# A change to a kernel

A Trainium2 kernel in raw Bass. Each change is traced through the code before it is run; then its result is given, and at the end why.

## The inputs

The reference program's inputs, by name, type and shape:

~~~text
L0_attn_x: float32 [4, 256, 512]
L0_attn_Wq: float32 [512, 512]
L0_attn_Wk: float32 [512, 128]
L0_attn_Wv: float32 [512, 128]
L0_attn_Wo: float32 [512, 512]
L0_ffn_w12: float32 [1024, 512]
L0_ffn_b12: float32 [1024]
L0_ffn_w3: float32 [512, 512]
L0_ffn_b3: float32 [512]
L0_c: float32 [4, 512]
L0_wmod: float32 [512, 3072]
~~~

## The kernel

This version passes the check below. Parts that the changes do not touch are left out, as marked.

~~~python
import numpy as np
from contextlib import ExitStack
import concourse.bass as bass
from concourse import mybir
B, S, D = 4, 256, 512
P = 128
DH = 16
NKV, G = 8, 4
KC = D // P
NT = S // P
M = 512
MC = M // P
NJ, NH = 4, 2
EPS = 1e-5
# ... lines 15 to 29 stand in the diff
        at(now, "max", b, 0)
# ... lines 31 to 60 stand in the diff
        at(prev, "down", b - 1, 1)
# ... lines 62 to 74 stand in the diff
SCHEDULE = make_schedule()
KINDS = {e[0] for e in SCHEDULE}
NTH = {e: sum(1 for f in SCHEDULE[:n] if f[0] == e[0]) for n, e in enumerate(SCHEDULE)}
# ... lines 78 to 84 stand in the diff
    with ctx:
        def sb(name, shape, dt=F32):
            return ctx.enter_context(nc.sbuf_tensor(name, shape, dt))
        def ps(name, shape, dt=F32):
            return ctx.enter_context(nc.psum_tensor(name, shape, dt))
        def sem(name):
            return ctx.enter_context(nc.semaphore(name))
        x_sb = sb("x_sb", [P, B, NT, D])
        wmod_sb = sb("wmod_sb", [P, 6, KC, D])
        wq_sb = sb("wq_sb", [P, KC, G, P])
        wk_sb = sb("wk_sb", [P, KC, P])
        wv_sb = sb("wv_sb", [P, KC, P])
        wo_sb = sb("wo_sb", [P, G, D])
        w12_sb = wmod_sb[:, 0:2].rearrange("p s k n -> p (s k n)").rearrange("p (k n) -> p k n", k=KC)
        w3_sb = wmod_sb[:, 2]
        gb3_sb = wmod_sb[:, 3]
# ... lines 101 to 111 stand in the diff
        modrow = sb("modrow", [64, 2, D])
        shift_sb = sb("shift_sb", [P, 2, KC, B])
# ... lines 114 to 120 stand in the diff
        rstd = sb("rstd", [P, NT])
        xn = sb("xn", [P, 2, NT, D])
# ... lines 123 to 138 stand in the diff
        gated = sb("gated", [P, 2, D])
        act_s = sb("act_s", [P, 2, S])
        a_t = sb("a_t", [P, MC, S])
        gate_dram = nc.dram_tensor("gate_dram", (2, B, D), F32, kind="Internal").ap()
        sc_ps = ps("sc_ps", [P, NJ, 512])
# ... lines 144 to 155 stand in the diff
        silu_step = sem("silu_step")
        gen_full = [sem("gen_full0"), sem("gen_full1")]
        mod_row = sem("mod_row")
        mod_ready = sem("mod_ready")
        gate_step = sem("gate_step")
        gb3_ready = sem("gb3_ready")
        bn_done = sem("bn_done")
        mv_ready = sem("mv_ready")
        rstd_step = sem("rstd_step")
        xn_ready = sem("xn_ready")
# ... lines 166 to 176 stand in the diff
        mt_ready = sem("mt_ready")
        st_full = sem("st_full")
        exp_done = sem("exp_done")
        mask_done = sem("mask_done")
        pv_done = sem("pv_done")
        rsum_ready = sem("rsum_ready")
        o_ready = sem("o_ready")
        gated_ready = sem("gated_ready")
        x2_ready = sem("x2_ready")
        x2b_ready = sem("x2b_ready")
# ... lines 187 to 194 left out
        def read_out(entry):
            kind, n = entry[0], NTH[entry]
            if kind == "mods":
                return (mod_row, entry[1] + 1) if entry[1] < 2 else (gate_step, 4)
            if kind == "modt":
                return mod_ready, 2 * (n + 1)
            if kind == "tr":
                return h_ready[entry[1] - 1], KC * entry[2] + 2 * (entry[3] + 1)
            if kind == "qk":
                return (raw_ready, n + 1) if entry[2] < 2 else (v_ready, NH * (entry[1] + 1))
            if kind == "mt":
                return mt_ready, n + 1
# ... lines 207 to 212 stand in the diff
        @block.sync
        def _(sp):
            sp.dma_start(c_sb[:], c_t).then_inc(got["c"], 16)
            sp.dma_start(x_sb[:, 0], x[0]).then_inc(got_x[0], 16)
            sp.dma_start(wmod_sb[:, 0:2], wmod[:, 0:2]).then_inc(got_mod[0], 16)
            sp.dma_start(ident_sb[:], ident).then_inc(got["ident"], 16)
            sp.dma_start(wq_sb[:], wq).then_inc(got["wq"], 16)
# ... lines 220 to 229 stand in the diff
            sp.dma_start(x_sb[:, 2], x[2]).then_inc(got_x[2], 16)
            sp.dma_start(x_sb[:, 3], x[3]).then_inc(got_x[3], 16)
# ... lines 232 to 272 stand in the diff
                    if n:
                        pool.wait_ge(xn_ready, NT * n)
                    nc.gpsimd.tensor_scalar(rstd[:].unsqueeze(2), mv[:, n % 2, :, 1:2], EPS, None, ALU.add).then_inc(rstd_step, 1)
# ... lines 276 to 319 stand in the diff
                    n = NTH[e]
                    if MASKED[u]:
                        pool.wait_ge(exp_done, 2 * (n + 1))
                        v = probs[:, n % 3].rearrange("p j (g q) -> p (j g) q", q=P)
                        nc.gpsimd.affine_select(out=v, in_=v, compare_op=ALU.is_ge, fill=0.0, base=0,
                                                pattern=[[0, NJ * G], [1, P]], channel_multiplier=-1).then_inc(mask_done, 1)
                elif e[0] == "wo":
                    _, b, qt = e
                    pool.wait_ge(gated_ready, ngated(e) + 1)
                    nc.gpsimd.tensor_tensor(x_sb[:, b, qt], gated[:, ngated(e) % 2], x_sb[:, b, qt], ALU.add).then_inc(x2_ready, 1)
                elif e[0] == "down":
                    _, b, t = e
                    n = NTH[e]
                    pool.wait_ge(gated_ready, ngated(e) + 1)
                    pool.wait_ge(x2b_ready, NT * (b + 1))
                    nc.gpsimd.tensor_tensor(x_sb[:, b, t], gated[:, ngated(e) % 2], x_sb[:, b, t], ALU.add).then_inc(out_ready, 1)
        @block.scalar
        def _(act):
            act.wait_ge(got["c"], 16)
            nc.scalar.activation(c_exp[:], c_sb[:], ACT.Exp, scale=-1.0).then_inc(silu_exp, 1)
            for e in SCHEDULE:
                if e[0] in GEN_KINDS:
                    bank, full, n2 = gen(e)
                if e[0] == "mods" and e[1] < 2:
                    act.wait_ge(full, n2 + 1)
                    nc.scalar.copy(modrow[:, e[1]], bank[0:64, :]).then_inc(mod_row, 1)
# ... lines 346 to 371 stand in the diff
                    if n >= 3:
                        act.wait_ge(pv_done, n - 2)
                    for j in range(0, NJ, 2):
                        nc.scalar.activation(probs[:, n % 3, j:j + 2], sc_ps[:, j:j + 2], ACT.Exp,
                                             scale=DH ** -0.5).then_inc(exp_done, 1)
                elif e[0] == "up":
                    _, b, mc = e
                    n = NTH[e]
                    act.wait_ge(full, n2 + 1)
                    act.wait_ge(got["b12"], 16)
                    if n >= 2:
                        act.wait_ge(a_ready, n - 1)
                    nc.scalar.activation(act_s[:, n % 2], bank[:, 0:S], ACT.Silu, bias=b12_sb[:, mc:mc + 1]).then_inc(act_ready, 1)
        @block.vector
        def _(dve):
            dve.wait_ge(silu_exp, 1)
            dve.wait_ge(zeroed, 1)
            nc.vector.tensor_scalar(c_exp[:], c_exp[:], 1.0, None, ALU.add).then_inc(silu_step, 1)
# ... lines 390 to 394 left out
            for e in SCHEDULE:
                if e[0] in GEN_KINDS:
                    bank, full, n2 = gen(e)
                if e[0] == "modt":
# ... lines 399 to 402 left out
                    nc.vector.tensor_scalar(scale_sb[:, i], v[:, :, 32:32 + B], 1.0, None, ALU.add).then_inc(mod_ready, 1)
                elif e == ("mods", 2, 0):
                    dve.wait_ge(full, n2 + 1)
                    nc.vector.tensor_scalar(g_sign[:], bank[0:64, :], 0.0, 2.0, ALU.is_ge, ALU.mult).then_inc(gate_step, 1)
                    nc.vector.tensor_scalar(g_rows[:], bank[0:64, :], -1.0, GATE_MIN, ALU.mult, ALU.max).then_inc(gate_step, 1)
                    dve.wait_ge(gate_step, 2)
                    nc.vector.tensor_tensor(g_rows[:], bank[0:64, :], g_rows[:], ALU.max).then_inc(gate_step, 1)
                    dve.wait_ge(gate_step, 3)
                    nc.vector.scalar_tensor_tensor(g_rows[:], g_sign[:], -1.0, g_rows[:], ALU.add, ALU.mult).then_inc(gate_step, 1)
                elif e[0] == "ln":
                    _, which, b = e
                    n = NTH[e]
                    if which == 1:
                        dve.wait_ge(got_x[b], 16)
                    else:
                        dve.wait_ge(x2_ready, NT * (b + 1))
                    if n:
                        dve.wait_ge(mv_ready, NT * n)
# ... lines 421 to 430 stand in the diff
                    dve.wait_ge(mod_ready, 2 * which)
                    if which == 1 and b >= 1:
                        dve.wait_ge(v_ready, 2 * b)
                    if which == 2 and b >= 1:
                        dve.wait_ge(a_ready, MC * b)
                    for k in range(2):
                        c = 2 * pair + k
                        ins = nc.vector.tensor_scalar(h_t[which - 1][:, c], bank[:, k * S:(k + 1) * S],
                                                      scale_sb[:, which - 1, c, b:b + 1], shift_sb[:, which - 1, c, b:b + 1],
# ... lines 440 to 482 stand in the diff
                    dve.wait_ge(pv_done, NU * b + (2 if qt == 0 else NU))
                    if n:
                        dve.wait_ge(o_ready, n)
                    nc.vector.reciprocal(rsum[:], sum_ps[:]).then_inc(rsum_ready, 1)
                    dve.wait_ge(rsum_ready, n + 1)
                    if n >= 2:
                        dve.wait_ge(gated_ready, ngated(("wo", *divmod(n - 2, NT))) + 1)
                    nc.vector.tensor_tensor(o_sb[:, n % 2], ot_ps[:], rsum[:], ALU.mult).then_inc(o_ready, 1)
                elif e[0] in ("wo", "down"):
                    _, b, t = e
# ... lines 493 to 505 stand in the diff
                    dve.wait_ge(act_ready, n + 1)
                    if b >= 1:
                        dve.wait_ge(gated_ready, ngated(("down", b - 1, NT - 1)) + 1)
                    nc.vector.scalar_tensor_tensor(a_t[:, mc], bank[:, S:2 * S], b12_sb[:, MC + mc:MC + mc + 1], act_s[:, n % 2],
                                                   ALU.add, ALU.mult).then_inc(a_ready, 1)
        @block.tensor
        def _(pe):
            for e in SCHEDULE:
                if e[0] in GEN_KINDS:
                    bank, full, n2 = gen(e)
                    if n2:
                        pe.wait_ge(*read_out(GEN_ORDER[GEN[e] - 2]))
                if e[0] == "mods":
# ... lines 519 to 521 left out
                    for k in range(KC):
                        for s in range(2):
                            last = nc.tensor.matmul(bank[32 * s:32 * s + 32, :], c_silu[:, k], wmod_sb[:, 2 * i + s, k],
                                                    start=(k == 0), stop=(k == KC - 1), skip_group_check=True)
                    last.then_inc(full, 1)
                elif e[0] == "modt":
                    i = e[1]
                    pe.wait_ge(mod_row, i + 1)
                    pe.wait_ge(got["ident"], 16)
                    for c in range(KC):
                        last = nc.tensor.transpose(bank[:, c * 64:(c + 1) * 64], modrow[:, i, c * P:(c + 1) * P], ident_sb[0:64, 0:64])
# ... lines 533 to 539 stand in the diff
                        for t in range(NT):
                            last = nc.tensor.transpose(bank[:, k * S + t * P:k * S + (t + 1) * P],
                                                       xn[:, n % 2, t, c * P:(c + 1) * P], ident_sb[:])
                    last.then_inc(full, 1)
                elif e[0] == "qk":
                    _, b, i = e
                    pe.wait_ge(h_ready[0], KC * (b + 1))
                    h1 = h_t[0]
                    if i < 2:
                        pe.wait_ge(got["wq"], 16)
                        for g in (2 * i, 2 * i + 1):
                            for k in range(KC):
                                last = nc.tensor.matmul(bank[:, (g % 2) * S:(g % 2 + 1) * S], wq_sb[:, k, g], h1[:, k],
                                                        start=(k == 0), stop=(k == KC - 1))
                    else:
                        pe.wait_ge(got["wk"], 16)
                        pe.wait_ge(got["wv"], 16)
                        for k in range(KC):
                            nc.tensor.matmul(bank[:, 0:S], wk_sb[:, k], h1[:, k], start=(k == 0), stop=(k == KC - 1))
                        for t in range(NT):
                            for k in range(KC):
                                last = nc.tensor.matmul(bank[:, S + t * P:S + (t + 1) * P], h1[:, k, t * P:(t + 1) * P],
                                                        wv_sb[:, k], start=(k == 0), stop=(k == KC - 1))
                    last.then_inc(full, 1)
# ... lines 564 to 615 stand in the diff
                    n = NTH[e]
                    qt, h, kt = UNITS[u]
                    pe.wait_ge(exp_done, 2 * (n + 1))
                    if MASKED[u]:
                        pe.wait_ge(mask_done, nmasked(b, u))
                    first, final = h == 0 and kt == 0, h == NH - 1 and kt == qt
                    if first:
                        pe.wait_ge(v_ready, 2 * (b + 1))
                        pe.wait_ge(zeroed, 7)
                        if NT * b + qt:
                            pe.wait_ge(o_ready, NT * b + qt)
                    for j in range(NJ):
                        r = slice(32 * j, 32 * j + 32)
                        nc.tensor.matmul(ot_ps[r, :], v_pad[:, b % 2, kt, h, j], probs[:, n % 3, j], start=first, stop=final,
                                         skip_group_check=True)
                    for j in range(NJ):
                        r = slice(32 * j, 32 * j + 32)
                        last = nc.tensor.matmul(sum_ps[r, :], ones_pad[:, h], probs[:, n % 3, j], start=first, stop=final,
                                                skip_group_check=True)
                    last.then_inc(pv_done, 1)
                elif e[0] == "wo":
                    _, b, qt = e
# ... lines 638 to 640 left out
                    for g in range(G):
                        last = nc.tensor.matmul(bank[:], o_sb[:, n % 2, g * P:(g + 1) * P], wo_sb[:, g], start=(g == 0), stop=(g == G - 1))
                    last.then_inc(full, 1)
                elif e[0] == "up":
                    _, b, mc = e
                    pe.wait_ge(h_ready[1], KC * (b + 1))
                    pe.wait_ge(got["w12"], 16)
                    for s in range(2):
                        col = s * M + mc * P
                        for k in range(KC):
                            last = nc.tensor.matmul(bank[:, s * S:(s + 1) * S], w12_sb[:, k, col:col + P], h_t[1][:, k],
                                                    start=(k == 0), stop=(k == KC - 1))
                    last.then_inc(full, 1)
                elif e[0] == "down":
                    _, b, t = e
                    pe.wait_ge(a_ready, MC * (b + 1))
                    pe.wait_ge(got["w3"], 16)
                    for mc in range(MC):
                        last = nc.tensor.matmul(bank[:], a_t[:, mc, t * P:(t + 1) * P], w3_sb[:, mc], start=(mc == 0), stop=(mc == MC - 1))
                    last.then_inc(full, 1)
def constants():
    f = np.float32
# ... lines 663 to 680 stand in the diff
    from concourse.bass_utils import run_bass_kernel_spmd
    def rows(a):
        a = np.asarray(a)
        return a.reshape(a.shape[0] // P, P, *a.shape[1:]).swapaxes(0, 1)
    arrays = {
# ... lines 686 to 693 stand in the diff
        "w3": rows(np.asarray(L0_ffn_w3).T),
        "b12": np.asarray(L0_ffn_b12).reshape(2 * MC, P).T,
        "b3": np.asarray(L0_ffn_b3).reshape(D),
        **constants(),
    }
    arrays = {k: np.ascontiguousarray(v) for k, v in arrays.items()}
    nc = bacc.Bacc("TRN2", target_bir_lowering=False, num_devices=1)
    aps = {k: nc.dram_tensor(f"in_{k}", v.shape, mybir.dt.from_np(v.dtype), kind="ExternalInput").ap() for k, v in arrays.items()}
    out = nc.dram_tensor("out", (B, NT, P, D), mybir.dt.float32, kind="ExternalOutput").ap()
    build(nc, out=out, **aps)
    r = run_bass_kernel_spmd(nc, [{f"in_{k}": v for k, v in arrays.items()}], core_ids=[0])
    return r.results[0]["out"].reshape(B, S, D)
~~~

## The check

Each version is built for the chip and then run in the instruction-level simulator with its race detector on. The run must end, and the outputs must be finite and agree with the reference within bounds. A version can fail by a data race, a semaphore race, a deadlock, NaN or inf, wrong values, a read of memory that it has not written, or a refusal by the build. The simulator fills memory that was never written with NaN and refuses most reads of bytes that still belong to an earlier tile. The race detector takes semaphore waits and drains, with what follows from them, as order. Queue order serves between TensorE's matmuls and transposes, except in the row-tile case below; on another engine it does not order a compute instruction's write after an earlier compute instruction's read, whatever the distance. It also counts as data races, when nothing orders them, two engines on one PSUM bank and 32-partition quadrant, reads included; two matmuls from different row tiles of one tiling mode into one bank and quadrant; and two Pool instructions in which different Q7 cores both read or both write the same 16 partitions, the cores being counted from each operand's start partition. A wait on an engine's compute instruction covers its earlier compute instructions. Most reads of SBUF or PSUM bytes last written under another tensor's name are refused, padding included.

## Change 1, to the kernel above

~~~diff
--- before.py
+++ after.py
@@ -15,15 +15,24 @@
 NEG = -3.0e38
 GATE_MIN = 0.25
 NPIECE = 3
+NV = NKV
+QW = G * S
+PAIRS = [(0, 0), (0, 1), (1, 0), (1, 1), (0, 2), (2, 0)]
+PR = DH * len(PAIRS)
+SR = PR + NPIECE
+MSTEPS = [(0, 0), (0, 1), (1, 0), (1, 1), (1, 2), (1, 3)]
+NM = len(MSTEPS)
 UNITS = [(qt, h, kt) for qt in range(NT) for h in range(NH) for kt in range(qt + 1)]
 NU = len(UNITS)
 MASKED = [qt == kt for qt, h, kt in UNITS]
 def make_schedule():
-    s = [("mods", 0, 0), ("ln", 1, 0), ("modt", 0, 0), ("tr", 1, 0, 0), ("tr", 1, 0, 1)]
-    s += [("qk", 0, i) for i in range(3)]
-    s += [("ln", 1, 1), ("tr", 1, 1, 0), ("tr", 1, 1, 1)]
+    s = [("mods", 0, 0), ("ln", 1, 0), ("xn", 1, 0), ("modt", 0, 0), ("tr", 1, 0, 0), ("tr", 1, 0, 1)]
+    s += [("ln", 1, 1), ("xn", 1, 1)]
+    for i in range(3):
+        s += [("qk", 0, i), ("rot", 0, i), ("split", 0, i), ("low", 0, i)]
+    s += [("tr", 1, 1, 0), ("tr", 1, 1, 1)]
     for b in range(B + 1):
-        now, prev, nxt = b < B, b >= 1, b + 1 < B
+        now, prev, nxt, nxt2 = b < B, b >= 1, b + 1 < B, b + 2 < B
         def at(ok, *stage):
             if ok:
                 s.append(stage)
@@ -31,30 +40,38 @@
         at(prev, "wo", b - 1, 1)
         at(prev, "ln", 2, b - 1)
         at(now, "max", b, 1)
-        at(nxt, "qk", b + 1, 0)
-        at(now, "max", b, 2)
-        at(nxt, "qk", b + 1, 1)
-        at(now, "max", b, 3)
-        at(nxt, "qk", b + 1, 2)
         at(b == 0, "mods", 1, 0)
         at(b == 0, "modt", 1, 0)
         at(b == 0, "mods", 2, 0)
-        at(now, "max", b, 4)
+        at(nxt, "qk", b + 1, 0)
         at(now, "mt", b, 0)
+        at(now, "max", b, 2)
+        at(nxt, "rot", b + 1, 0)
+        at(nxt, "qk", b + 1, 1)
+        at(prev, "xn", 2, b - 1)
+        at(now, "max", b, 3)
+        at(nxt, "split", b + 1, 0)
+        at(nxt, "rot", b + 1, 1)
         at(prev, "tr", 2, b - 1, 0)
         at(prev, "tr", 2, b - 1, 1)
+        at(now, "max", b, 4)
+        at(nxt, "low", b + 1, 0)
+        at(nxt, "split", b + 1, 1)
+        at(nxt, "qk", b + 1, 2)
+        at(prev, "up", b - 1, 0)
+        at(prev, "up", b - 1, 1)
         at(now, "max", b, 5)
-        at(prev, "up", b - 1, 0)
-        at(now, "max", b, 6)
-        at(prev, "up", b - 1, 1)
-        at(now, "max", b, 7)
+        at(nxt, "low", b + 1, 1)
+        at(nxt, "rot", b + 1, 2)
         at(prev, "up", b - 1, 2)
         at(prev, "up", b - 1, 3)
+        at(now, "mt", b, 1)
         at(now, "st", b, 0)
-        at(now, "mt", b, 1)
+        at(nxt, "split", b + 1, 2)
+        at(prev, "down", b - 1, 0)
         at(now, "st", b, 1)
+        at(nxt, "low", b + 1, 2)
         at(now, "pv", b, 0)
-        at(prev, "down", b - 1, 0)
         at(now, "st", b, 2)
         at(now, "pv", b, 1)
         at(now, "norm", b, 0)
@@ -62,13 +79,14 @@
         at(now, "st", b, 3)
         at(now, "wo", b, 0)
         at(now, "pv", b, 2)
-        at(b + 2 < B, "ln", 1, b + 2)
+        at(nxt2, "ln", 1, b + 2)
         at(now, "st", b, 4)
         at(now, "pv", b, 3)
-        at(b + 2 < B, "tr", 1, b + 2, 0)
+        at(nxt2, "xn", 1, b + 2)
+        at(nxt2, "tr", 1, b + 2, 0)
         at(now, "st", b, 5)
         at(now, "pv", b, 4)
-        at(b + 2 < B, "tr", 1, b + 2, 1)
+        at(nxt2, "tr", 1, b + 2, 1)
         at(now, "pv", b, 5)
         at(now, "norm", b, 1)
     return s
@@ -78,7 +96,7 @@
 GEN_KINDS = ("mods", "modt", "tr", "qk", "mt", "wo", "up", "down")
 GEN_ORDER = [e for e in SCHEDULE if e[0] in GEN_KINDS]
 GEN = {e: n for n, e in enumerate(GEN_ORDER)}
-def build(nc, x, c_t, wmod, wq, wk, wv, wo, w12, w3, b12, b3, rope, half_cols, ident, ident16, mask16, sel16, out):
+def build(nc, x, c_t, wmod, wq, wk, wv, wo, w12, w3, b12, b3, rope, ident, ident16, mask16, out):
     F32, BF16 = mybir.dt.float32, mybir.dt.bfloat16
     ALU, ACT, AX = mybir.AluOpType, mybir.ActivationFunctionType, mybir.AxisListType
     ctx = ExitStack()
@@ -101,11 +119,9 @@
         b12_sb = sb("b12_sb", [P, 2 * MC])
         b3_sb = sb("b3_sb", [P, D])
         rope_sb = sb("rope_sb", [P, 2, S])
-        half_sb = sb("half_sb", [P, NH])
         ident_sb = sb("ident_sb", [P, P])
         ident16_sb = sb("ident16_sb", [P, P], BF16)
         mask16_sb = sb("mask16_sb", [P, P], BF16)
-        sel16_sb = sb("sel16_sb", [P, NH, P], BF16)
         c_sb = sb("c_sb", [P, KC, B])
         c_exp = sb("c_exp", [P, KC, B])
         c_silu = sb("c_silu", [P, KC, 32])
@@ -114,7 +130,7 @@
         scale_sb = sb("scale_sb", [P, 2, KC, B])
         g_sign = sb("g_sign", [64, D])
         g_rows = sb("g_rows", [64, D])
-        gate_sb = sb("gate_sb", [P, 2, B, D])
+        gate_sb = sb("gate_sb", [P, 2, 2, D])
         eps_half = sb("eps_half", [P, NT])
         st6 = sb("st6", [P, NT, 6])
         mv = sb("mv", [P, 2, NT, 2])
@@ -123,16 +139,17 @@
         h_t = [sb("h1_t", [P, KC, S]), sb("h2_t", [P, KC, S])]
         raw = sb("raw", [P, 2, 2 * S])
         shuf = sb("shuf", [P, 2, 2 * S])
-        rcos = sb("rcos", [P, 2, 2 * S])
-        krot = sb("krot", [P, S])
-        q_rot = sb("q_rot", [P, 2, G, S])
-        k_pad = sb("k_pad", [P, 2, NH, S])
+        pieces = sb("pieces", [P, 2, 3, 2 * S], BF16)
+        q_st0 = sb("q_st0", [P, NV * QW], BF16)
+        q_st1 = wmod_sb[:, 4:6].rearrange("p s k n -> p (s k n)").bitcast(BF16)
+        q_st = [q.rearrange("p (v g s) -> p v g s", v=NV, g=G) for q in (q_st0[:], q_st1)]
+        k_st = sb("k_st", [P, 2, NV, S], BF16)
         v_pad = sb("v_pad", [P, 2, NT, NH, NJ, 32])
         ones_pad = sb("ones_pad", [P, NH, 32])
-        mx = sb("mx", [P, NT, G, 2 * NJ])
-        mres = sb("mres", [P, 2, G, 2 * NJ])
-        m3 = sb("m3", [P, NT, G, P], BF16)
-        m_t = sb("m_t", [P, NT, G * P], BF16)
+        mx = sb("mx", [P, NT, NV * G])
+        mres = sb("mres", [P, 2, NV * G])
+        m3 = sb("m3", [P, NT, NPIECE, NV * G], BF16)
+        m_t = sb("m_t", [NPIECE * NV * G, NT, P], BF16)
         probs = sb("probs", [P, 3, NJ, G * P])
         rsum = sb("rsum", [P, G * P])
         o_sb = sb("o_sb", [P, 2, G * P])
@@ -144,12 +161,14 @@
         ot_ps = ps("ot_ps", [P, 512])
         sum_ps = ps("sum_ps", [P, 512])
         gen_ps = [ps("gen0_ps", [P, 512]), ps("gen1_ps", [P, 512])]
-        loads = ["c", "ident", "rope", "half", "bf", "wq", "wk", "wv", "wo", "w12", "w3", "b12", "b3"]
+        loads = ["c", "ident", "rope", "bf", "wq", "wk", "wv", "wo", "w12", "w3", "b12", "b3"]
         got = {k: sem(f"got_{k}") for k in loads}
         got_x = [sem(f"got_x{b}") for b in range(B)]
         got_mod = [sem(f"got_mod{i}") for i in range(3)]
         gate_stored = sem("gate_stored")
-        got_gate = sem("got_gate")
+        got_gate = [sem("got_gate0"), sem("got_gate1")]
+        stacked_in = [[sem(f"stacked{k}_{i}") for i in range(3)] for k in range(2)]
+        m_stacked = [sem("m_stacked0"), sem("m_stacked1")]
         stored = sem("stored")
         zeroed = sem("zeroed")
         silu_exp = sem("silu_exp")
@@ -166,11 +185,13 @@
         h_ready = [sem("h1_ready"), sem("h2_ready")]
         raw_ready = sem("raw_ready")
         v_ready = sem("v_ready")
-        shuf_ready = sem("shuf_ready")
         rsin_ready = sem("rsin_ready")
         rcos_ready = sem("rcos_ready")
         rot_ready = sem("rot_ready")
-        qk_ready = sem("qk_ready")
+        high_ready = sem("high_ready")
+        rest_ready = sem("rest_ready")
+        mid_ready = sem("mid_ready")
+        low_ready = sem("low_ready")
         max_full = sem("max_full")
         max_done = sem("max_done")
         piece = sem("piece")
@@ -207,6 +228,8 @@
             if kind == "up":
                 return a_ready, n + 1
             return gated_ready, ngated(entry) + 1
+        def stacked(b, i):
+            return stacked_in[b % 2][i], 16 * len(PAIRS) * (b // 2 + 1)
         def nmasked(b, u):
             return b * sum(MASKED) + sum(MASKED[:u + 1])
         block = ctx.enter_context(nc.Block())
@@ -220,10 +243,8 @@
             sp.dma_start(wk_sb[:], wk).then_inc(got["wk"], 16)
             sp.dma_start(wv_sb[:], wv).then_inc(got["wv"], 16)
             sp.dma_start(rope_sb[:], rope).then_inc(got["rope"], 16)
-            sp.dma_start(half_sb[:], half_cols).then_inc(got["half"], 16)
             sp.dma_start(ident16_sb[:], ident16).then_inc(got["bf"], 16)
             sp.dma_start(mask16_sb[:], mask16).then_inc(got["bf"], 16)
-            sp.dma_start(sel16_sb[:], sel16).then_inc(got["bf"], 16)
             sp.dma_start(x_sb[:, 1], x[1]).then_inc(got_x[1], 16)
             sp.dma_start(wmod_sb[:, 2:4], wmod[:, 2:4]).then_inc(got_mod[1], 16)
             sp.dma_start(wmod_sb[:, 4:6], wmod[:, 4:6]).then_inc(got_mod[2], 16)
@@ -232,41 +253,66 @@
             sp.dma_start(wo_sb[:], wo).then_inc(got["wo"], 16)
             sp.dma_start(b3_sb[:], b3.partition_broadcast(P)).then_inc(got["b3"], 16)
             sp.dma_start(b12_sb[:], b12).then_inc(got["b12"], 16)
-            sp.wait_ge(mod_row, 1)
-            sp.dma_start(w12_sb, w12).then_inc(got["w12"], 16)
-            sp.wait_ge(mod_row, 2)
-            sp.dma_start(w3_sb, w3).then_inc(got["w3"], 16)
-            sp.wait_ge(gate_step, 4)
-            for s in range(2):
-                sp.dma_start(gate_dram[s], g_rows[32 * s:32 * s + B, :]).then_inc(gate_stored, 16)
-            sp.wait_ge(gate_stored, 32)
-            sp.dma_start(gate_sb[:].rearrange("p s b n -> p (s b n)"),
-                         gate_dram.rearrange("s b n -> (s b n)").partition_broadcast(P)).then_inc(got_gate, 16)
+            def load_gates(b):
+                sp.dma_start(gate_sb[:, b % 2], gate_dram[:, b].partition_broadcast(P)).then_inc(got_gate[b % 2], 16)
             for e in SCHEDULE:
-                if e[0] == "down":
+                n = NTH[e]
+                if e == ("modt", 0, 0):
+                    sp.wait_ge(mod_row, 1)
+                    sp.dma_start(w12_sb, w12).then_inc(got["w12"], 16)
+                elif e == ("modt", 1, 0):
+                    sp.wait_ge(mod_row, 2)
+                    sp.dma_start(w3_sb, w3).then_inc(got["w3"], 16)
+                elif e == ("mods", 2, 0):
+                    sp.wait_ge(gate_step, 4)
+                    for s in range(2):
+                        sp.dma_start(gate_dram[s], g_rows[32 * s:32 * s + B, :]).then_inc(gate_stored, 16)
+                    sp.wait_ge(gate_stored, 32)
+                    load_gates(0)
+                    load_gates(1)
+                elif e[0] == "low":
+                    _, b, i = e
+                    sp.wait_ge(mid_ready, n + 1)
+                    sp.wait_ge(low_ready, n + 1)
+                    if b >= 2:
+                        sp.wait_ge(st_full, NU * (b - 1))
+                    if b == 1:
+                        sp.wait_ge(gate_step, 4)
+                    for slot, (pq, pk) in enumerate(PAIRS):
+                        rows = slice(DH * slot, DH * slot + DH)
+                        if i < 2:
+                            dst, piece_n, w = q_st[b % 2][rows, :, 2 * i:2 * i + 2, :].rearrange("d v g s -> d v (g s)"), pq, 2 * S
+                        else:
+                            dst, piece_n, w = k_st[rows, b % 2], pk, S
+                        sp.dma_start(dst, pieces[:, n % 2, piece_n, 0:w]).then_inc(stacked_in[b % 2][i], 16)
+                elif e[0] == "mt":
+                    _, b, qt = e
+                    sp.wait_ge(mt_ready, n + 1)
+                    if b >= 2:
+                        sp.wait_ge(st_full, NU * (b - 1))
+                    sp.dma_start(q_st[b % 2][PR:SR, :, :, qt * P:(qt + 1) * P].rearrange("t v g s -> t (v g) s"),
+                                 m_t[:, qt]).then_inc(m_stacked[qt], 16)
+                elif e[0] == "down":
                     _, b, t = e
-                    n = NTH[e]
                     sp.wait_ge(out_ready, n + 1)
                     sp.dma_start(out[b, t], x_sb[:, b, t]).then_inc(stored, 16)
+                    if t == NT - 1 and b + 2 < B:
+                        load_gates(b + 2)
             sp.wait_ge(stored, 16 * B * NT)
         @block.gpsimd
         def _(pool):
             nc.gpsimd.memset(c_silu[:], 0.0).then_inc(zeroed, 1)
             nc.gpsimd.memset(eps_half[:], -0.5).then_inc(zeroed, 1)
             nc.gpsimd.memset(v_pad[:], 0.0).then_inc(zeroed, 1)
-            nc.gpsimd.memset(m3[:], 0.0).then_inc(zeroed, 1)
+            pool.wait_ge(zeroed, 3)
+            nc.gpsimd.memset(k_st[PR:SR], 1.0).then_inc(zeroed, 1)
+            pool.wait_ge(zeroed, 4)
             nc.gpsimd.memset(ones_pad[:], 0.0).then_inc(zeroed, 1)
             pool.wait_ge(zeroed, 5)
             for h in range(NH):
                 nc.gpsimd.memset(ones_pad[:, h, 16 * h:16 * h + 16], 1.0).then_inc(zeroed, 1)
             for e in SCHEDULE:
-                if e == ("mods", 2, 0):
-                    pool.wait_ge(got_gate, 16)
-                    pool.wait_ge(got["b3"], 16)
-                    pool.wait_ge(mod_row, 2)
-                    for b in range(B):
-                        nc.gpsimd.tensor_tensor(gb3_sb[:, b], gate_sb[:, 1, b], b3_sb[:], ALU.mult).then_inc(gb3_ready, 1)
-                elif e[0] == "ln":
+                if e[0] == "ln":
                     _, which, b = e
                     n = NTH[e]
                     pool.wait_ge(mv_ready, NT * (n + 1))
@@ -276,44 +322,42 @@
                     pool.wait_ge(rstd_step, 2 * n + 1)
                     nc.gpsimd.tensor_tensor(rstd[:], rstd[:], eps_half[:], ALU.pow).then_inc(rstd_step, 1)
                     pool.wait_ge(rstd_step, 2 * n + 2)
-                    if n >= 2:
-                        w0, b0 = next(f[1:] for f in SCHEDULE if f[0] == "ln" and NTH[f] == n - 2)
-                        pool.wait_ge(h_ready[w0 - 1], KC * (b0 + 1))
+                elif e[0] == "xn" and e[1] == 2:
+                    b = e[2]
+                    pool.wait_ge(got_gate[b % 2], 16 * (b // 2 + 1))
+                    pool.wait_ge(got["b3"], 16)
+                    pool.wait_ge(mod_row, 2)
+                    nc.gpsimd.tensor_tensor(gb3_sb[:, b], gate_sb[:, b % 2, 1], b3_sb[:], ALU.mult).then_inc(gb3_ready, 1)
+                    pool.wait_ge(gb3_ready, b + 1)
+                    pool.wait_ge(xn_ready, NT * (NTH[e] + 1))
                     for t in range(NT):
-                        nc.gpsimd.tensor_scalar(xn[:, n % 2, t], x_sb[:, b, t], mv[:, n % 2, t, 0:1], rstd[:, t:t + 1],
-                                                ALU.subtract, ALU.mult).then_inc(xn_ready, 1)
-                    if which == 2:
-                        pool.wait_ge(gb3_ready, b + 1)
-                        pool.wait_ge(xn_ready, NT * (n + 1))
-                        for t in range(NT):
-                            nc.gpsimd.tensor_tensor(x_sb[:, b, t], x_sb[:, b, t], gb3_sb[:, b], ALU.add).then_inc(x2b_ready, 1)
+                        nc.gpsimd.tensor_tensor(x_sb[:, b, t], x_sb[:, b, t], gb3_sb[:, b], ALU.add).then_inc(x2b_ready, 1)
                 elif e[0] == "qk":
-                    _, b, i = e
-                    n = NTH[e]
-                    w = 2 * S if i < 2 else S
-                    pool.wait_ge(raw_ready, n + 1)
+                    n = NTH[e]
+                    w = 2 * S if e[2] < 2 else S
+                    pool.wait_ge(rsin_ready, 2 * n + 2)
                     pool.wait_ge(got["rope"], 16)
-                    if n >= 2:
-                        pool.wait_ge(rot_ready, n - 1)
-                    nc.gpsimd.tensor_tensor(
-                        rcos[:, n % 2, 0:w].rearrange("p (g s) -> p g s", s=S),
-                        raw[:, n % 2, 0:w].rearrange("p (g s) -> p g s", s=S),
-                        rope_sb[:, 0:1, :].to_broadcast([P, w // S, S]), ALU.mult).then_inc(rcos_ready, 1)
+                    v = raw[:, n % 2, 0:w].rearrange("p (g s) -> p g s", s=S)
+                    nc.gpsimd.tensor_tensor(v, v, rope_sb[:, 0:1, :].to_broadcast([P, w // S, S]), ALU.mult).then_inc(rcos_ready, 1)
+                elif e[0] == "low":
+                    n = NTH[e]
+                    w = 2 * S if e[2] < 2 else S
+                    pool.wait_ge(mid_ready, n + 1)
+                    nc.gpsimd.tensor_tensor(pieces[:, n % 2, 2, 0:w], shuf[:, n % 2, 0:w], pieces[:, n % 2, 1, 0:w],
+                                            ALU.subtract).then_inc(low_ready, 1)
                 elif e[0] == "mt":
                     _, b, qt = e
                     n = NTH[e]
-                    pool.wait_ge(max_done, 2 * G * b + G * (qt + 1))
+                    pool.wait_ge(max_done, NM * b + (2 if qt == 0 else NM))
                     if b >= 1:
                         pool.wait_ge(mt_ready, n - 1)
-                    slot = m3[:, qt].rearrange("p g (j r) -> p g j r", r=32)
-                    rest = mx[:, qt].rearrange("p g (j h) -> p g j h", h=NH)
+                    rest = mx[:, qt]
                     for k in range(NPIECE):
                         if k:
-                            nxt = mres[:, k - 1].rearrange("p g (j h) -> p g j h", h=NH)
-                            nc.gpsimd.tensor_tensor(nxt, rest, slot[:, :, :, k - 1:k + 3:3], ALU.add).then_inc(piece, 1)
+                            nc.gpsimd.tensor_tensor(mres[:, k - 1], rest, m3[:, qt, k - 1], ALU.add).then_inc(piece, 1)
                             pool.wait_ge(piece, 5 * n + 2 * k)
-                            rest = nxt
-                        nc.gpsimd.tensor_scalar(slot[:, :, :, k:k + 4:3], rest, -1.0, None, ALU.mult).then_inc(piece, 1)
+                            rest = mres[:, k - 1]
+                        nc.gpsimd.tensor_scalar(m3[:, qt, k], rest, -1.0, None, ALU.mult).then_inc(piece, 1)
                         pool.wait_ge(piece, 5 * n + 2 * k + 1)
                 elif e[0] == "st":
                     _, b, u = e
@@ -346,26 +390,36 @@
                 elif e[0] == "qk":
                     _, b, i = e
                     n = NTH[e]
+                    w = 2 * S if i < 2 else S
                     act.wait_ge(full, n2 + 1)
                     if n >= 2:
-                        act.wait_ge(shuf_ready, n - 1)
-                        act.wait_ge(rcos_ready, n - 1)
-                    if i < 2:
-                        nc.scalar.copy(raw[:, n % 2], bank[:]).then_inc(raw_ready, 1)
-                    else:
-                        nc.scalar.copy(raw[:, n % 2, 0:S], bank[:, 0:S]).then_inc(raw_ready, 1)
+                        act.wait_ge(rest_ready, n - 1)
+                    nc.scalar.copy(raw[:, n % 2, 0:w], bank[:, 0:w]).then_inc(raw_ready, 1)
+                    if i == 2:
                         if b >= 2:
                             act.wait_ge(pv_done, NU * (b - 1))
                         act.wait_ge(zeroed, 3)
                         for h in range(NH):
                             src = bank[:, S:2 * S].rearrange("p (t h j d) -> p t h j d", t=NT, h=NH, j=NJ)
                             nc.scalar.copy(v_pad[:, b % 2, :, h, :, 16 * h:16 * h + 16], src[:, :, h]).then_inc(v_ready, 1)
+                elif e[0] == "rot":
+                    n = NTH[e]
+                    w = 2 * S if e[2] < 2 else S
+                    act.wait_ge(rot_ready, n + 1)
+                    if n >= 2:
+                        act.wait_ge(*stacked(*divmod(n - 2, 3)))
+                    nc.scalar.copy(pieces[:, n % 2, 0, 0:w], raw[:, n % 2, 0:w]).then_inc(high_ready, 1)
+                elif e[0] == "split":
+                    n = NTH[e]
+                    w = 2 * S if e[2] < 2 else S
+                    act.wait_ge(rest_ready, n + 1)
+                    nc.scalar.copy(pieces[:, n % 2, 1, 0:w], shuf[:, n % 2, 0:w]).then_inc(mid_ready, 1)
                 elif e[0] == "mt":
                     _, b, qt = e
                     act.wait_ge(full, n2 + 1)
                     if b >= 1:
-                        act.wait_ge(st_full, NU * (b - 1) + (2 if qt == 0 else NU))
-                    nc.scalar.copy(m_t[:, qt], bank[:].bitcast(BF16)[:, 0:G * P]).then_inc(mt_ready, 1)
+                        act.wait_ge(m_stacked[qt], 16 * b)
+                    nc.scalar.copy(m_t[:, qt], bank[0:NPIECE * NV * G, :].bitcast(BF16)[:, 0:P]).then_inc(mt_ready, 1)
                 elif e[0] == "st":
                     n = NTH[e]
                     act.wait_ge(st_full, n + 1)
@@ -421,10 +475,15 @@
                     for t in range(NT):
                         nc.vector.bn_stats(st6[:, t], x_sb[:, b, t]).then_inc(bn_done, 1)
                     dve.wait_ge(bn_done, NT * (n + 1))
-                    if n >= 2:
-                        dve.wait_ge(xn_ready, NT * (n - 1))
                     for t in range(NT):
                         nc.vector.bn_aggr(mv[:, n % 2, t], st6[:, t]).then_inc(mv_ready, 1)
+                elif e[0] == "xn":
+                    _, which, b = e
+                    n = NTH[e]
+                    dve.wait_ge(rstd_step, 2 * n + 2)
+                    for t in range(NT):
+                        nc.vector.tensor_scalar(xn[:, n % 2, t], x_sb[:, b, t], mv[:, n % 2, t, 0:1], rstd[:, t:t + 1],
+                                                ALU.subtract, ALU.mult).then_inc(xn_ready, 1)
                 elif e[0] == "tr":
                     _, which, b, pair = e
                     dve.wait_ge(full, n2 + 1)
@@ -440,43 +499,42 @@
                                                       ALU.mult, ALU.add)
                         ins.then_inc(h_ready[which - 1], 1)
                 elif e[0] == "qk":
-                    _, b, i = e
-                    n = NTH[e]
-                    w = 2 * S if i < 2 else S
+                    n = NTH[e]
+                    w = 2 * S if e[2] < 2 else S
                     dve.wait_ge(raw_ready, n + 1)
                     dve.wait_ge(got["rope"], 16)
                     if n >= 2:
-                        dve.wait_ge(rot_ready, n - 1)
-                    nc.vector.stream_shuffle(shuf[:, n % 2, 0:w], raw[:, n % 2, 0:w],
-                                             [16 * (r // 16) + (r % 16 + 8) % 16 for r in range(32)]).then_inc(shuf_ready, 1)
-                    dve.wait_ge(shuf_ready, n + 1)
-                    v = shuf[:, n % 2, 0:w].rearrange("p (g s) -> p g s", s=S)
-                    nc.vector.tensor_tensor(v, v, rope_sb[:, 1:2, :].to_broadcast([P, w // S, S]), ALU.mult).then_inc(rsin_ready, 1)
-                    dve.wait_ge(rsin_ready, n + 1)
+                        dve.wait_ge(low_ready, n - 1)
+                    for lo in (0, P // 2):
+                        src, dst = slice(lo, lo + P // 2), slice(P // 2 - lo, P - lo)
+                        nc.vector.tensor_tensor(shuf[dst, n % 2, 0:w].rearrange("p (g s) -> p g s", s=S),
+                                                raw[src, n % 2, 0:w].rearrange("p (g s) -> p g s", s=S),
+                                                rope_sb[src, 1:2, :].to_broadcast([P // 2, w // S, S]), ALU.mult).then_inc(rsin_ready, 1)
+                elif e[0] == "rot":
+                    n = NTH[e]
+                    w = 2 * S if e[2] < 2 else S
+                    dve.wait_ge(rsin_ready, 2 * n + 2)
                     dve.wait_ge(rcos_ready, n + 1)
-                    if b >= 2:
-                        dve.wait_ge(st_full, NU * (b - 1))
-                    if i < 2:
-                        nc.vector.tensor_tensor(q_rot[:, b % 2, 2 * i:2 * i + 2], v, rcos[:, n % 2].rearrange("p (g s) -> p g s", s=S),
-                                                ALU.add).then_inc(rot_ready, 1)
-                    else:
-                        if b:
-                            dve.wait_ge(qk_ready, NH * b)
-                        nc.vector.tensor_tensor(krot[:], shuf[:, n % 2, 0:S], rcos[:, n % 2, 0:S], ALU.add).then_inc(rot_ready, 1)
-                        dve.wait_ge(rot_ready, n + 1)
-                        dve.wait_ge(got["half"], 16)
-                        for h in range(NH):
-                            nc.vector.tensor_scalar(k_pad[:, b % 2, h], krot[:], half_sb[:, h:h + 1], None, ALU.mult).then_inc(qk_ready, 1)
+                    nc.vector.tensor_tensor(raw[:, n % 2, 0:w], raw[:, n % 2, 0:w], shuf[:, n % 2, 0:w], ALU.add).then_inc(rot_ready, 1)
+                elif e[0] == "split":
+                    n = NTH[e]
+                    w = 2 * S if e[2] < 2 else S
+                    dve.wait_ge(high_ready, n + 1)
+                    dve.wait_ge(rot_ready, n + 1)
+                    nc.vector.tensor_tensor(shuf[:, n % 2, 0:w], raw[:, n % 2, 0:w], pieces[:, n % 2, 0, 0:w],
+                                            ALU.subtract).then_inc(rest_ready, 1)
                 elif e[0] == "max":
                     _, b, s = e
                     n = NTH[e]
-                    qt, g = divmod(s, G)
+                    qt, part = MSTEPS[s]
                     kw = (qt + 1) * P
+                    heads = NJ * 512 // kw
                     dve.wait_ge(max_full, n + 1)
-                    if b >= 1 and g == 0:
+                    if b >= 1 and part == 0:
                         dve.wait_ge(piece, 5 * (NT * (b - 1) + qt + 1))
-                    nc.vector.reduce_max(mx[:, qt, g].rearrange("p (j h) -> p j h", h=NH),
-                                         sc_ps[:, :, 0:2 * kw].rearrange("p j (h k) -> p j h k", h=NH), AX.X).then_inc(max_done, 1)
+                    nc.vector.reduce_max(mx[:, qt, part * heads:(part + 1) * heads],
+                                         sc_ps[:].rearrange("p b n -> p (b n)").rearrange("p (h k) -> p h k", k=kw),
+                                         AX.X).then_inc(max_done, 1)
                 elif e[0] == "norm":
                     _, b, qt = e
                     n = NTH[e]
@@ -493,13 +551,13 @@
                     n = ngated(e)
                     branch = 0 if e[0] == "wo" else 1
                     dve.wait_ge(full, n2 + 1)
-                    dve.wait_ge(got_gate, 16)
+                    dve.wait_ge(got_gate[b % 2], 16 * (b // 2 + 1))
                     if n >= 2:
                         dve.wait_ge(x2_ready, sum(1 for f in SCHEDULE if f[0] == "wo" and ngated(f) <= n - 2))
                         k = sum(1 for f in SCHEDULE if f[0] == "down" and ngated(f) <= n - 2)
                         if k:
                             dve.wait_ge(out_ready, k)
-                    nc.vector.tensor_tensor(gated[:, n % 2], bank[:], gate_sb[:, branch, b], ALU.mult).then_inc(gated_ready, 1)
+                    nc.vector.tensor_tensor(gated[:, n % 2], bank[:], gate_sb[:, b % 2, branch], ALU.mult).then_inc(gated_ready, 1)
                 elif e[0] == "up":
                     _, b, mc = e
                     n = NTH[e]
@@ -533,7 +591,7 @@
                     last.then_inc(full, 1)
                 elif e[0] == "tr":
                     _, which, b, pair = e
-                    n = NTH[("ln", which, b)]
+                    n = NTH[("xn", which, b)]
                     pe.wait_ge(xn_ready, NT * (n + 1))
                     for k in range(2):
                         c = 2 * pair + k
@@ -564,52 +622,48 @@
                 elif e[0] == "max":
                     _, b, s = e
                     n = NTH[e]
-                    qt, g = divmod(s, G)
+                    qt, part = MSTEPS[s]
                     kw = (qt + 1) * P
+                    per_bank = 512 // kw
                     if n:
                         pe.wait_ge(max_done, n)
                     if s == 0:
-                        pe.wait_ge(rot_ready, 3 * (b + 1))
-                        pe.wait_ge(qk_ready, NH * (b + 1))
-                        pe.wait_ge(got["bf"], 48)
+                        for i in range(3):
+                            pe.wait_ge(*stacked(b, i))
+                        pe.wait_ge(got["bf"], 32)
                         if b:
                             pe.wait_ge(exp_done, 2 * NU * b)
-                    for j in range(NJ):
-                        r = slice(32 * j, 32 * j + 32)
-                        nc.tensor.matmul(sc_ps[:, j, 0:2 * kw].rearrange("p (h k) -> p h k", h=NH),
-                                         q_rot[r, b % 2, g, qt * P:(qt + 1) * P], k_pad[r, b % 2, :, 0:kw],
+                    for k in range(NJ):
+                        heads = sc_ps[:, k].rearrange("p (h k) -> p h k", k=kw)
+                        nc.tensor.matmul(heads[:, :, qt * P:kw], ident16_sb[:], mask16_sb[:].unsqueeze(1).to_broadcast([P, per_bank, P]),
                                          start=True, stop=False, skip_group_check=True)
-                    for j in range(NJ):
-                        last = nc.tensor.matmul(sc_ps[:, j, 0:2 * kw].rearrange("p (h k) -> p h k", h=NH)[:, :, qt * P:kw],
-                                                ident16_sb[:], mask16_sb[:].unsqueeze(1).to_broadcast([P, NH, P]),
-                                                start=False, stop=True, skip_group_check=True)
+                        for i in range(per_bank):
+                            v, g = divmod((part * NJ + k) * per_bank + i, G)
+                            last = nc.tensor.matmul(heads[:, i], q_st[b % 2][0:PR, v, g, qt * P:(qt + 1) * P],
+                                                    k_st[0:PR, b % 2, v, 0:kw], start=False, stop=(i == per_bank - 1),
+                                                    skip_group_check=True)
                     last.then_inc(max_full, 1)
                 elif e[0] == "mt":
                     _, b, qt = e
                     n = NTH[e]
                     pe.wait_ge(piece, 5 * (n + 1))
-                    pe.wait_ge(got["bf"], 48)
-                    out16 = bank[:].bitcast(BF16)
-                    for g in range(G):
-                        last = nc.tensor.transpose(out16[:, g * P:(g + 1) * P], m3[:, qt, g], ident16_sb[:])
-                    last.then_inc(full, 1)
+                    pe.wait_ge(got["bf"], 32)
+                    nc.tensor.transpose(bank[0:NPIECE * NV * G, :].bitcast(BF16)[:, 0:P],
+                                        m3[:, qt].rearrange("p t h -> p (t h)"), ident16_sb[:]).then_inc(full, 1)
                 elif e[0] == "st":
                     _, b, u = e
                     n = NTH[e]
                     qt, h, kt = UNITS[u]
                     if u == 0:
-                        pe.wait_ge(max_done, 2 * G * (b + 1))
-                    pe.wait_ge(mt_ready, NT * b + qt + 1)
+                        pe.wait_ge(max_done, NM * (b + 1))
+                        pe.wait_ge(zeroed, 4)
+                    pe.wait_ge(m_stacked[qt], 16 * (b + 1))
                     if n:
                         pe.wait_ge(exp_done, 2 * n)
                     for j in range(NJ):
-                        r = slice(32 * j, 32 * j + 32)
-                        nc.tensor.matmul(sc_ps[:, j].rearrange("p (g q) -> p g q", q=P), k_pad[r, b % 2, h, kt * P:(kt + 1) * P],
-                                         q_rot[r, b % 2, :, qt * P:(qt + 1) * P], start=True, stop=False, skip_group_check=True)
-                    for j in range(NJ):
-                        r = slice(32 * j, 32 * j + 32)
-                        last = nc.tensor.matmul(sc_ps[:, j], sel16_sb[r, h], m_t[r, qt], start=False, stop=True,
-                                                skip_group_check=True)
+                        v = 2 * j + h
+                        last = nc.tensor.matmul(sc_ps[:, j].rearrange("p (g q) -> p g q", q=P), k_st[0:SR, b % 2, v, kt * P:(kt + 1) * P],
+                                                q_st[b % 2][0:SR, v, :, qt * P:(qt + 1) * P], start=True, stop=True)
                     last.then_inc(st_full, 1)
                 elif e[0] == "pv":
                     _, b, u = e
@@ -663,18 +717,15 @@
     bf16 = mybir.dt.np(mybir.dt.bfloat16)
     inv_freq = f(1.0) / f(10000.0) ** (np.arange(0, DH, 2, dtype=f) / f(DH))
     freqs = np.arange(S, dtype=f)[:, None] * inv_freq[None, :]
-    d = np.arange(P) % DH
+    d = np.arange(P) // NV
     cos = np.cos(freqs)[:, d % (DH // 2)].T
-    sin = np.sin(freqs)[:, d % (DH // 2)].T * np.where(d < DH // 2, f(-1), f(1))[:, None]
+    sin = np.sin(freqs)[:, d % (DH // 2)].T * np.where(d < DH // 2, f(1), f(-1))[:, None]
     rope = np.stack([cos, sin], 1).astype(f)
     row = np.arange(P)
-    half_cols = np.stack([(row // DH) % 2 == h for h in range(NH)], 1).astype(f)
     ident = np.eye(P, dtype=f)
     mask16 = np.where(row[None, :] > row[:, None], f(NEG), f(0)).astype(bf16)
-    sel = np.stack([(row % 32) // NPIECE == h for h in range(NH)], 1)
-    sel16 = np.repeat(sel[:, :, None], P, 2).astype(bf16)
-    return {"rope": rope, "half_cols": half_cols, "ident": ident, "ident16": ident.astype(bf16),
-            "mask16": mask16, "sel16": sel16}
+    return {"rope": rope, "ident": ident, "ident16": ident.astype(bf16),
+            "mask16": mask16}
 def kernel(L0_attn_x, L0_attn_Wq, L0_attn_Wk, L0_attn_Wv, L0_attn_Wo, L0_ffn_w12, L0_ffn_b12, L0_ffn_w3, L0_ffn_b3,
            L0_c, L0_wmod):
     import concourse.bacc as bacc
@@ -686,8 +737,8 @@
         "x": np.asarray(L0_attn_x).reshape(B, NT, P, D).transpose(0, 2, 1, 3),
         "c_t": rows(np.asarray(L0_c).T),
         "wmod": rows(np.asarray(L0_wmod).reshape(D, 6, D)[:, [0, 1, 3, 4, 2, 5]]).transpose(0, 2, 1, 3),
-        "wq": rows(np.asarray(L0_attn_Wq).reshape(D, NH, NJ, G, DH).transpose(0, 3, 2, 1, 4).reshape(D, G, P)),
-        "wk": rows(np.asarray(L0_attn_Wk).reshape(D, NH, NJ, DH).transpose(0, 2, 1, 3).reshape(D, P)),
+        "wq": rows(np.asarray(L0_attn_Wq).reshape(D, NH, NJ, G, DH).transpose(0, 3, 4, 2, 1).reshape(D, G, P)),
+        "wk": rows(np.asarray(L0_attn_Wk).reshape(D, NH, NJ, DH).transpose(0, 3, 2, 1).reshape(D, P)),
         "wv": rows(np.asarray(L0_attn_Wv)),
         "wo": np.asarray(L0_attn_Wo).reshape(NH, NJ, G, DH, D).transpose(1, 0, 3, 2, 4).reshape(P, G, D),
         "w12": rows(np.asarray(L0_ffn_w12).T),
~~~

### Trace

1. Hunks in order, no judgement.
- Constants: NV=8, QW=1024, PR=96, SR=99, NM=6, MSTEPS.
- Schedule: new stages `xn`, `rot`, `split`, `low`; six `max` steps per b; `down`, `mt`, `up` move.
- Tensors: `half_sb`, `sel16_sb`, `rcos`, `krot`, `q_rot`, `k_pad` go. `pieces`, `q_st0`, `q_st1` (view of `wmod_sb[:, 4:6]`) and `k_st` come. `gate_sb` is halved; `mx`, `mres`, `m3`, `m_t` are reshaped.
- Semaphores: `got_gate` pair, `stacked_in`, `m_stacked`, `high/rest/mid/low_ready`.
- SP: DMAs follow the schedule; stacking DMAs, `m_t` DMAs and gate reloads are new.
- Pool: `k_st[PR:SR]` memset, in-place cos product, `low`; `xn` leaves Pool.
- ACT: `rot` and `split` bf16 copies, smaller `m_t` copy.
- DVE: `xn`, half-swapped sine product, `rot`, `split`, new `max` views.
- PE: K=96 max matmuls, a 96-row transpose, K=99 st matmuls.
- Host: wq/wk column order and sine sign.

2. Space, per partition. The old tensors shrink by 520+8192+4096+1024+8192+4096+1664+1536 = 29320; the new ones add 6144+16384+8192 = 30720, so the net is +1400. Running sum of the new set: x and wmod 65536; wq, wk, wv, wo 86016; through `mask16_sb` 91168; c tensors 91808; modrow, shift, scale 96160; g tensors 100256; gate 108448; small statistics 108544; xn and h_t 124928; raw and shuf 133120; pieces 139264; q_st0 155648; k_st 163840; v_pad 167936; ones, mx, mres 168704; m3, m_t 169600; probs 194176; the rest 210560. The Trainium skill's SBUF page gives about 208 KiB = 212992 usable. About 2.4 KB remains, and alignment of tiny tensors costs under 200 bytes. It fits, narrowly.

3. Do the rotary values survive the new layout? Wq is transposed to (G, DH, NJ, NH), so partition p = 8d + v with v = 2j + h. Dimensions d 0..7 lie in partitions 0:64. `shuf[64:128] = raw[0:64] * sin[0:64]` needs +x1·sin, and `shuf[0:64]` needs -x2·sin. The host gives +1 for d < 8 and -1 otherwise, indexed by source. Both inputs start in the same quadrant; only the output shifts by 64. Right.

4. Hazards on `raw` and `shuf` at index n. ACT writes raw after `rest_ready, n - 1`. That split (n-2) waited for `high_ready` (ACT's read) and `rot_ready`, which itself waited for Pool's `rcos_ready`. DVE writes shuf after `low_ready, n - 1`; Pool's `low` n-2 waited for `mid_ready`, hence ACT's read. Pool's in-place product waits for both sine halves, `2 * n + 2`. Split overwrites shuf after `rot_ready, n + 1`, which covers DVE's own earlier read. All ordered by waits.

5. Hazards on `pieces`. ACT at `rot` n=5, i.e. (1,2), waits `stacked(1, 0)` = 96 on `stacked_in[1][0]`. SP issues those six DMAs at `low` (1,0), earlier in the schedule than `rot` (1,2). n=2 waits stacked(0,0), issued in the prologue. The full 96 means all six have landed, so no partial count is trusted. Piece 1 and piece 2 writes follow that wait through ACT order and `mid_ready`. Could b+2's DMAs meet an older wait? They need `mid_ready` of a later ACT stage and `st_full, NU * (b - 1)`, both after the old waits.

6. Stacking indices. `q_st` view is 8·4·256 = 8192 bf16; `wmod_sb[:, 4:6]` is 4096 fp32, the same bytes. Destination [16, 8, 512] against source [128, 512]: row-major p = 8d + v matches "d v". The partition is dim 0 on both sides. `m_t` rows are 32t + 4v + g, against "t (v g) s" [3, 32, 128]. The shapes differ while the counts agree; whether the builder accepts this is not printed and the Trainium skill does not say for the Python call. The chip side has no objection.

7. Is `wmod_sb[:, 4:6]` still being read when b=1 lands there? SP waits `gate_step, 4`, which follows DVE's read of the mods 2 bank and so its matmuls. The `mt` DMA for b=1 comes later on SP, after the same wait. Same tensor name as well. For b=2, `low` (2,0) waits st_full ≥ 6; for b=3, ≥ 12: the prior readers of that parity.

8. `k_st[96:99]` memset: Pool cores are counted from partition 96, so core 0 writes what core 6 writes elsewhere. `pool.wait_ge(zeroed, 3)` and `pool.wait_ge(zeroed, 4)` fence it on both sides. Counts then run 5, 6, 7, and pv's 7 still holds. Stacking writes rows 0:96 only, and PE waits `zeroed, 4`.

9. With `xn` moved to DVE, two waits go. `bn_aggr` n rewrites mv[n%2] after DVE's own read in xn n-2. Queue order is not enough. But DVE at xn n-1 waited `rstd_step` 2n, whose Pool writer had waited `xn_ready, NT * (n-1)`. That closes it, and Pool's mv read likewise. The xn buffer: xn3 = (2,0) reuses xn1 = (1,1), and DVE's `tr` (1,1) waited for PE's `full`. xn4 = (1,3) reuses (1,2); xn5 = (2,1) reuses (2,0); xn6 = (2,2) reuses (1,3); xn7 = (2,3) reuses (2,1). Each time both `tr` stages come earlier. ln and xn share one order, and each xn precedes the next ln, so no cycle over rstd.

10. Max and mt. qt=0: kw=128, 16 heads per step, 2 steps; qt=1: 8 heads, 4 steps. In each bank the mask matmul starts, clearing the bits of the bank, and writes columns 128:256 of each head when qt=1; the later start=False matmuls overwrite 0:128 and add to 128:256. The PSUM page describes exactly this. K=128 and K=96 both begin at row 0, so no second row tile arises. Pool waits NM·b+2 or +6, both posted earlier in schedule order. Five piece increments per mt remain (1+2+2). m3 reuse is held by `mt_ready, n - 1`, m_t reuse by `m_stacked[qt], 16 * b`.

11. St: 96 product rows plus three rows of -max times 1.0, in one start/stop matmul per bank. `m_stacked[qt], 16 * (b + 1)` precedes the read; `max_done` and `exp_done` free the banks. The six pairs keep every product down to about 2^-16, leaving errors near fp32 size.

12. Gates. `load_gates(b + 2)` follows out_ready of `down` (b,1), after DVE's gate reads (via gated_ready) and Pool's earlier gb3 read. `got_gate[b % 2]` thresholds 16, 32 match. In `xn` (2,b) x_sb is changed by Pool only after `xn_ready, NT * (NTH[e] + 1)`. `gate_dram[:, b].partition_broadcast(P)` gives [P, 2, D], matching the destination, if the call accepts two dimensions.

13. Deadlock. SP at `down` (b-1,0) has already issued the `mt` (b,1) DMA that `st` needs; `low` (b+1,2) follows, with its consumers in the next round. `qk` (b+1,2) waits on `split` (b+1,0), listed before it. The SP waits for modt, mods 2 and down name the same or earlier stages. Gen-bank waits name the stage two earlier. No backward wait appears.

14. Weighing. No race, unwritten read or wrong index was found. The riskiest new access is the b=1 stacking into `wmod_sb[:, 4:6]`, closed by `sp.wait_ge(gate_step, 4)`. What remains is build risk: unequal DMA shapes and 2.4 KB of SBUF slack. The forecast is a pass.

Verdict before the run: it passes the check (chance of passing: 82 in 100).

### Result

The version passed the check.

## Why change 1 passed

A near version failed with a data race:

~~~text
RaceCondition: Serialization hazard (Pool instruction with Q7 core 6 writing SBUF partitions 96-111 then Pool instruction with Q7 core 0 writing SBUF partitions 96-111): the earlier instruction is Pool instruction #7 and engine Pool is only synchronized with Pool instructions through #4 when the current instruction issues; two Q7 cores both reading, or both writing, the same 16 SBUF partitions at the same time can corrupt data and hang the Pool engine (seen on trn2 hardware). Make the Pool engine wait for the earlier instruction's completion before it issues the current one.
Earlier instruction:
[cut]
~~~

From that version to this one:

~~~diff
--- before.py
+++ after.py
@@ -168,5 +168,5 @@
         gate_stored = sem("gate_stored")
         got_gate = [sem("got_gate0"), sem("got_gate1")]
-        q_stacked = [sem("q_stacked0"), sem("q_stacked1")]
+        stacked_in = [[sem(f"stacked{k}_{i}") for i in range(3)] for k in range(2)]
         m_stacked = [sem("m_stacked0"), sem("m_stacked1")]
         stored = sem("stored")
@@ -229,7 +229,6 @@
                 return a_ready, n + 1
             return gated_ready, ngated(entry) + 1
-        def stacked(n):
-            b, i = divmod(n, 3)
-            return 16 * len(PAIRS) * (3 * (b // 2) + i + 1)
+        def stacked(b, i):
+            return stacked_in[b % 2][i], 16 * len(PAIRS) * (b // 2 + 1)
         def nmasked(b, u):
             return b * sum(MASKED) + sum(MASKED[:u + 1])
@@ -286,5 +285,5 @@
                         else:
                             dst, piece_n, w = k_st[rows, b % 2], pk, S
-                        sp.dma_start(dst, pieces[:, n % 2, piece_n, 0:w]).then_inc(q_stacked[b % 2], 16)
+                        sp.dma_start(dst, pieces[:, n % 2, piece_n, 0:w]).then_inc(stacked_in[b % 2][i], 16)
                 elif e[0] == "mt":
                     _, b, qt = e
@@ -306,5 +305,7 @@
             nc.gpsimd.memset(eps_half[:], -0.5).then_inc(zeroed, 1)
             nc.gpsimd.memset(v_pad[:], 0.0).then_inc(zeroed, 1)
+            pool.wait_ge(zeroed, 3)
             nc.gpsimd.memset(k_st[PR:SR], 1.0).then_inc(zeroed, 1)
+            pool.wait_ge(zeroed, 4)
             nc.gpsimd.memset(ones_pad[:], 0.0).then_inc(zeroed, 1)
             pool.wait_ge(zeroed, 5)
@@ -407,5 +408,5 @@
                     act.wait_ge(rot_ready, n + 1)
                     if n >= 2:
-                        act.wait_ge(q_stacked[(n - 2) // 3 % 2], stacked(n - 2))
+                        act.wait_ge(*stacked(*divmod(n - 2, 3)))
                     nc.scalar.copy(pieces[:, n % 2, 0, 0:w], raw[:, n % 2, 0:w]).then_inc(high_ready, 1)
                 elif e[0] == "split":
@@ -628,5 +629,6 @@
                         pe.wait_ge(max_done, n)
                     if s == 0:
-                        pe.wait_ge(q_stacked[b % 2], stacked(3 * b + 2))
+                        for i in range(3):
+                            pe.wait_ge(*stacked(b, i))
                         pe.wait_ge(got["bf"], 32)
                         if b:
~~~

The easiest place to break is the new Pool memset of `k_st[PR:SR]`, partitions 96 to 98. Pool's Q7 cores are counted from the operand's start partition, a rule that the check states and the message agrees with. Core 0 therefore writes in 96-111. In the full-height memsets of `v_pad` and `ones_pad` core 6 writes that group.

The near version lacked `pool.wait_ge(zeroed, 3)` before this memset and `pool.wait_ge(zeroed, 4)` after it. Its message gives core 6, then core 0, both writing 96-111, with Pool synchronized only through #4 when the earlier instruction is #7. The message does not name the tensors, but the `k_st` memset is the only Pool instruction that starts at partition 96, so it is the later one; the earlier is a full-height memset before it, likely that of `v_pad`. The first wait orders that pair. The second orders `k_st` before `ones_pad`, a reverse pair that no run shows. The skill page on GPSIMD says that consecutive Pool instructions are no barrier between cores and asks for a wait on completion where one reads what another core wrote; the case of two writes comes from the check and the message.

The near diff also gives the stacking stages one semaphore per parity and `i`. With one per parity, later DMAs of the same parity could help fill a threshold; the DMA page warns of this for transfers in flight together. That fault is not run: the message stops at Pool. Here each wait asks for all 96 of its six DMAs, then 192.

On a chip. No chip run of this version is shown, and a pass in the simulator leaves that open.

The trace in hindsight. The forecast was right. Step 8 decided it: it counted the cores from partition 96, named cores 0 and 6, and quoted both fences. Step 5 covered the other repaired place, with the full 96 for n=2 and n=5. The SBUF sum recounts to 210560 bytes, about 2,200 below the usable space of about 212,800. Steps 6 and 12 left open whether the builder takes the unequal DMA shapes and the broadcast; the pass settles both, as it does the SBUF fit. Step 14 ranked the write into `wmod_sb[:, 4:6]` as riskiest, whereas the near run broke at the memset closed in step 8.

To carry over. When a change adds a Pool write starting above partition 0, count the Q7 cores from that start and look for a completion wait between it and each neighbouring Pool write whose other core covers the same 16 partitions.
